# A change to a kernel

A Trainium2 kernel in raw Bass. Each change is traced through the code before it is run; then its result is given, and at the end why.

## The inputs

The reference program's inputs, by name, type and shape:

~~~text
r_bottom_output: float32 [2048, 128]
ids: int32 [2048, 26]
tbl_0: float32 [1000, 128]
tbl_1: float32 [1250, 128]
tbl_2: float32 [1250, 128]
tbl_3: float32 [1250, 128]
tbl_4: float32 [1250, 128]
tbl_5: float32 [1000, 128]
tbl_6: float32 [1250, 128]
tbl_7: float32 [1000, 128]
tbl_8: float32 [1250, 128]
tbl_9: float32 [125000, 128]
tbl_10: float32 [12500, 128]
tbl_11: float32 [1000, 128]
tbl_12: float32 [1250, 128]
tbl_13: float32 [1000, 128]
tbl_14: float32 [1000, 128]
tbl_15: float32 [1000, 128]
tbl_16: float32 [12500, 128]
tbl_17: float32 [1250, 128]
tbl_18: float32 [1000, 128]
tbl_19: float32 [12500, 128]
tbl_20: float32 [1250, 128]
tbl_21: float32 [12500, 128]
tbl_22: float32 [1250, 128]
tbl_23: float32 [1000, 128]
tbl_24: float32 [12500, 128]
tbl_25: float32 [1000, 128]
W_top1: float32 [479, 512]
b_top1: float32 [512]
W_top2: float32 [512, 256]
b_top2: float32 [256]
W_top3: float32 [256, 1]
~~~

## The kernel

This version passes the check below.

~~~python
from contextlib import ExitStack
import numpy as np
import concourse.bass as bass
from concourse import mybir
F32 = mybir.dt.float32
F16 = mybir.dt.float16
BF16 = mybir.dt.bfloat16
I32 = mybir.dt.int32
ALU = mybir.AluOpType
ACT = mybir.ActivationFunctionType
P = 128
BATCH = 2048
D = 128
NTAB = 26
NF = NTAB + 1
FP = 32
TILES = BATCH // P
TB = 2
BLOCKS = TILES // TB
NB = TB * P
S = 4
Q = P // S
QB = TB * Q
UQ = 16
UNITS = Q // UQ
K = (NF - 1) // 2
FC = 9
PC = FC * K
NC = NF // FC
GW = NF + K
H1, H2 = 512, 256
V = 1000
VP = 125
VC = V // VP
SPLIT = 3
PICKABLE = [0, 5, 7, 11, 13, 14, 15]
TABLE_AT = [f for f in range(NTAB) if f not in PICKABLE] + PICKABLE
X = len(PICKABLE)
X0 = NF - X
FIRST_PICK = [X0 + 1, X0]
ORDER = [0] + [f + 1 for f in TABLE_AT]
def cut(start, sizes, end):
    out = []
    for n in sizes:
        out.append(range(start, start + n))
        start += n
    assert start == end
    return out
ROWS = [cut(0, [4, 4, 4, 4, 4, 1], FIRST_PICK[0]), cut(0, [4, 4, 4, 4, 3, 1], FIRST_PICK[1])]
PICKS = [cut(FIRST_PICK[0], [2, 2, 2], NF), cut(FIRST_PICK[1], [3, 2, 2], NF)]
NR, NP = 6, 3
CUT_ORDER = list(range(1, X)) + [0]
STEPS = [("pick", 0, 0), ("gram", 1, 0), ("rows", 0, 0), ("gram", 1, 1), ("rows", 0, 1), ("pick", 0, 1),
         ("rows", 0, 2), ("pick", 0, 2), ("rows", 0, 3), ("pick", 1, 0), ("rows", 0, 4), ("rows", 0, 5),
         ("pick", 1, 1), ("gram", 0, 0), ("rows", 1, 0), ("gram", 0, 1), ("rows", 1, 1), ("dense", 1),
         ("rows", 1, 2), ("pick", 1, 2), ("rows", 1, 3), ("dense", 2), ("rows", 1, 4), ("rows", 1, 5), ("dense", 3)]
LAST_STEPS = [("pick", 0, 0), ("gram", 1, 0), ("rows", 0, 0), ("gram", 1, 1), ("rows", 0, 1), ("pick", 0, 1),
              ("rows", 0, 2), ("pick", 0, 2), ("rows", 0, 3), ("pick", 1, 0), ("rows", 0, 4), ("rows", 0, 5),
              ("pick", 1, 1), ("gram", 0, 0), ("gram", 0, 1), ("rows", 1, 0), ("rows", 1, 1), ("dense", 1),
              ("bottom", 0), ("rows", 1, 2), ("pick", 1, 2), ("dense", 2), ("rows", 1, 3), ("dense", 3),
              ("dense", 1, 0), ("rows", 1, 4), ("dense", 2, 0), ("dense", 3, 0), ("rows", 1, 5)]
GROUP_AT = {step: n for n, step in enumerate(s for s in STEPS if s[0] in ("pick", "rows"))}
GROUPS = len(GROUP_AT)
RING = 3
assert GROUPS % RING == 0
assert list(GROUP_AT) == [s for s in LAST_STEPS if s[0] in ("pick", "rows")]
ROWS_END = [GROUP_AT["rows", t, NR - 1] + 1 for t in range(TB)]
PICKS_END = [max(GROUP_AT["pick", t, g] for g in range(NP)) + 1 for t in range(TB)]
TILE_START = [min(n for s, n in GROUP_AT.items() if s[1] == t) for t in range(TB)]
TILE_END = [max(n for s, n in GROUP_AT.items() if s[1] == t) + 1 for t in range(TB)]
MLP = 7
RUNS = BLOCKS + 1
SP_SAMPLES, POOL_SAMPLES = range(0, 3), range(3, S)
def pair_rows():
    rows = []
    for f in range(NF):
        for k in range(1, K + 1):
            a, b = sorted((ORDER[f], ORDER[(f + k) % NF]))
            rows.append(a * NF - a * (a + 1) // 2 + b - a - 1)
    return rows
def wait(eng, sem, value):
    if isinstance(value, int) and value <= 0:
        return
    eng.wait_ge(sem, value)
def tower(nc, bottom, idx_rows, idx_cols, tables, w1p, w1b, b1, w2, b2, w3, consts, out):
    with ExitStack() as ctx:
        def sb(name, shape, dt=F32):
            return ctx.enter_context(nc.sbuf_tensor(name, shape, dt))
        def sem(name):
            return ctx.enter_context(nc.semaphore(name))
        const = sb("const", [P, P + VC])
        ident = const[:, 0:P]
        w1p_sb = sb("w1p_sb", [PC, NC, H1])
        w1b_sb = sb("w1b_sb", [P, H1])
        w2_sb = sb("w2_sb", [P, H1 // P, H2])
        w3_sb = sb("w3_sb", [P, H2 // P])
        b1_sb = sb("b1_sb", [P, H1 // P])
        b2_sb = sb("b2_sb", [P, H2 // P])
        parts = sb("parts", [VP, X, SPLIT, VC, D], BF16)
        raw = [sb(f"raw{n}", [VP, VC, D]) for n in range(2)]
        idx = [sb(f"idx{t}", [P, FIRST_PICK[0] - 1], I32) for t in range(TB)]
        rows = [sb(f"rows{t}", [P, FIRST_PICK[t], D]) for t in range(TB)]
        ids32 = [sb(f"ids32_{t}", [P, X * P], I32) for t in range(TB)]
        ids16 = [sb(f"ids16_{t}", [P, X * P], F16) for t in range(TB)]
        onehot = [sb(f"onehot{t}", [VP, VC, X * P], BF16) for t in range(TB)]
        feat = [sb(f"feat{t}", [P, Q, S, FP]) for t in range(TB)]
        gram = sb("gram", [P, NF, QB])
        gram_last = gram[:, :, :].rearrange("p g q -> p (g q)").rearrange("p (t g q) -> p t g q", t=TB, g=NF)
        pairs = sb("pairs", [PC, NC, S, QB])
        pairs_last = pairs[:, :, :, :].rearrange("p c s q -> p (c s q)")\
            .rearrange("p (t c s q) -> p t c s q", t=TB, c=NC, s=S)
        botT = sb("botT", [P, S, TB, Q])
        h1 = sb("h1", [P, H1 // P, NB])
        h2 = sb("h2", [P, H2 // P, NB])
        y = sb("y", [1, BLOCKS, NB])
        scratch = nc.dram_tensor("scratch", (BLOCKS - 1, P, GW, QB), F32, kind="Internal").ap()
        scratch_last = nc.dram_tensor("scratch_last", (TB, P, GW, Q), F32, kind="Internal").ap()
        turn_ps = ctx.enter_context(nc.psum_tensor("turn_ps", [P, RING, 4, P], F32))
        gram_ps = ctx.enter_context(nc.psum_tensor("gram_ps", [P, 2, 512], F32))
        mlp_ps = ctx.enter_context(nc.psum_tensor("mlp_ps", [P, 2, 2, NB], F32))
        const_in = sem("const_in")
        weights_in = sem("weights_in")
        raw_in = [sem(f"raw_in{n}") for n in range(2)]
        split = sem("split")
        part_lo = sem("part_lo")
        pad_zero = sem("pad_zero")
        idx_in = [sem(f"idx_in{t}") for t in range(TB)]
        bottom_in = [sem(f"bottom_in{t}") for t in range(TB)]
        ids_in = [sem(f"ids_in{t}") for t in range(TB)]
        gathered = [[sem(f"gathered{t}_{k}") for k in range(NR)] for t in range(TB)]
        tile_open = sem("tile_open")
        group_done = sem("group_done")
        group_out = sem("group_out")
        ids_fp16 = sem("ids_fp16")
        onehot_done = sem("onehot_done")
        unit_done = sem("unit_done")
        unit_out = sem("unit_out")
        gram_stored = sem("gram_stored")
        pairs_in = [sem(f"pairs_in{c}") for c in range(NC)]
        pairs_in_pool = [sem(f"pairs_in_pool{c}") for c in range(NC)]
        bot_done = sem("bot_done")
        mlp_done = sem("mlp_done")
        mlp_out = sem("mlp_out")
        y_stored = sem("y_stored")
        block = ctx.enter_context(nc.Block())
        def pair_rows_of(scratch_of, c, s):
            flat = scratch_of[s * FP:(s + 1) * FP, :, :].rearrange("f g q -> (f g) q")
            at = FC * c * (GW + 1) + 1
            return flat[at:at + FC * (GW + 1), :].rearrange("(f g) n -> f g n", g=GW + 1)[:, 0:K, :]
        @block.sync
        def _(sp):
            def load_ids(b, t):
                T = TB * b + t
                wait(sp, ids_fp16, T - 1)
                sp.dma_start(ids32[t][:, :], idx_cols[T].to_broadcast((P, X * P))).then_inc(ids_in[t], 16)
            def load_tile(b, t):
                T = TB * b + t
                wait(sp, group_done, GROUPS * (b - 1) + ROWS_END[t])
                sp.dma_start(idx[t][:, :], idx_rows[T]).then_inc(idx_in[t], 16)
                sp.dma_start(rows[t][:, 0, :], bottom[T]).then_inc(bottom_in[t], 16)
            def store_gram(units, gram_of, scratch_of):
                sp.wait_ge(unit_out, units)
                sp.dma_start(scratch_of[:, 0:NF, :], gram_of).then_inc(gram_stored, 16)
                sp.dma_start(scratch_of[:, NF:GW, :], gram_of[:, 0:K, :]).then_inc(gram_stored, 16)
            def load_pairs(run, pairs_of, scratch_of, samples=range(S)):
                sp.wait_ge(gram_stored, 2 * 16 * (run + 1))
                sp.wait_ge(bot_done, min(run, BLOCKS - 1) + 1 if isinstance(run, int) else run + 1)
                for c in range(NC):
                    for s in samples:
                        sp.dma_start(pairs_of(c, s), pair_rows_of(scratch_of, c, s)).then_inc(pairs_in[c], 16)
            def store_block(b):
                store_gram(TB * UNITS * (b + 1), gram[:, :, :], scratch[b])
            def load_block(b):
                load_pairs(b, lambda c, s: pairs[:, c, s, :], scratch[b])
            def store_y(blocks, samples, runs):
                sp.wait_ge(mlp_out, MLP * runs)
                sp.dma_start(out[:, blocks, samples], y[:, blocks, samples]).then_inc(y_stored, 16)
            def load_raw(n):
                wait(sp, part_lo, n - 1)
                sp.dma_start(raw[n % 2][:, :, :], tables[PICKABLE[CUT_ORDER[n]]].rearrange("(c p) d -> p c d", p=VP))\
                    .then_inc(raw_in[n % 2], 16)
            load_tile(0, 0)
            load_ids(0, 0)
            sp.dma_start(const[:, :], consts).then_inc(const_in, 16)
            load_raw(0)
            load_raw(1)
            load_tile(0, 1)
            load_ids(0, 1)
            for n in range(2, X):
                load_raw(n)
            for dst, src in ((w1p_sb, w1p), (w1b_sb, w1b), (w2_sb, w2), (w3_sb, w3), (b1_sb, b1), (b2_sb, b2)):
                sp.dma_start(dst[:], src).then_inc(weights_in, 16)
            load_ids(1, 0)
            load_tile(1, 0)
            with sp.Fori(1, BLOCKS - 1) as i:
                load_ids(i, 1)
                load_tile(i, 1)
                store_block(i - 1)
                load_ids(i + 1, 0)
                load_block(i - 1)
                load_tile(i + 1, 0)
            load_ids(BLOCKS - 1, 1)
            load_tile(BLOCKS - 1, 1)
            store_block(BLOCKS - 2)
            load_block(BLOCKS - 2)
            for t in range(TB):
                store_gram(TB * UNITS * (BLOCKS - 1) + UNITS * (t + 1), gram_last[:, t, :, :], scratch_last[t])
                load_pairs(BLOCKS - 1 + t, lambda c, s: pairs_last[:, t, c, s, :], scratch_last[t],
                           range(S) if t == 0 else SP_SAMPLES)
            store_y(slice(0, BLOCKS - 1), slice(0, NB), BLOCKS - 1)
            store_y(slice(BLOCKS - 1, BLOCKS), slice(0, P), BLOCKS)
            store_y(slice(BLOCKS - 1, BLOCKS), slice(P, NB), RUNS)
            sp.wait_ge(y_stored, 16 * 3)
        @block.gpsimd
        def _(pool):
            def gather_tile(b, t):
                pool.wait_ge(idx_in[t], 16 * (b + 1))
                wait(pool, group_done, GROUPS * (b - 1) + ROWS_END[t])
                pool.sem_inc(tile_open, 1)
                for k, group in enumerate(ROWS[t]):
                    for j in group:
                        if j == 0:
                            continue
                        pool.indirect_dma_start(
                            rows[t][:, j, :], None, tables[TABLE_AT[j - 1]],
                            bass.IndirectOffsetOnAxis(ap=idx[t][:, j - 1:j], axis=0)).then_inc(gathered[t][k], 16)
            for t in range(TB):
                gather_tile(0, t)
            with pool.Fori(1, BLOCKS) as i:
                for t in range(TB):
                    gather_tile(i, t)
            pool.wait_ge(gram_stored, 2 * 16 * RUNS)
            pool.wait_ge(bot_done, BLOCKS)
            for c in range(NC):
                for s in POOL_SAMPLES:
                    pool.dma_start(pairs_last[:, TB - 1, c, s, :], pair_rows_of(scratch_last[TB - 1], c, s))\
                        .then_inc(pairs_in_pool[c], 16)
        @block.tensor
        def _(pe):
            def group_slot(b, n):
                wait(pe, group_out, GROUPS * b + n - RING + 1)
            def turn_rows(b, t, k):
                n = GROUP_AT["rows", t, k]
                group_slot(b, n)
                if k == 0:
                    pe.wait_ge(bottom_in[t], 16 * (b + 1))
                loads = len([j for j in ROWS[t][k] if j])
                pe.wait_ge(gathered[t][k], 16 * loads * (b + 1))
                for a, j in enumerate(ROWS[t][k]):
                    last = pe.transpose(turn_ps[:, n % RING, a, :], rows[t][:, j, :], ident)
                last.then_inc(group_done, 1)
            def pick_rows(b, t, g):
                n = GROUP_AT["pick", t, g]
                group_slot(b, n)
                pe.wait_ge(onehot_done, TB * b + t + 1)
                for a, j in enumerate(PICKS[t][g]):
                    x = j - X0
                    if isinstance(b, int) and b == 0:
                        pe.wait_ge(part_lo, CUT_ORDER.index(x) + 1)
                    for c in range(VC):
                        for m in range(SPLIT):
                            last = pe.matmul(turn_ps[:, n % RING, a, :], parts[:, x, m, c, :],
                                             onehot[t][:, c, x * P:(x + 1) * P],
                                             start=(c == 0 and m == 0), stop=(c == VC - 1 and m == SPLIT - 1))
                last.then_inc(group_done, 1)
            def gram_unit(b, t, u):
                T = TB * b + t
                if u == 0:
                    pe.wait_ge(group_out, GROUPS * b + TILE_END[t])
                wait(pe, unit_out, UNITS * T + u - 1)
                for r in range(UQ):
                    for s in range(S):
                        last = pe.matmul(gram_ps[s * FP:(s + 1) * FP, u % 2, r * NF:(r + 1) * NF],
                                         feat[t][:, u * UQ + r, s, :], feat[t][:, u * UQ + r, s, 0:NF],
                                         start=(r == 0), stop=True, skip_group_check=True)
                last.then_inc(unit_done, 1)
            def dense(run, layer, t=None):
                n = NB if t is None else P
                if layer == 1:
                    pe.wait_ge(bot_done, run + 1)
                    if t is not None:
                        pe.wait_ge(mlp_out, MLP * run)
                    if isinstance(run, int) and run == 0:
                        pe.wait_ge(weights_in, 16 * 6)
                    bot = botT[:, :, :, :].rearrange("d s t q -> d (s t q)") if t is None else botT[:, :, t, :]
                    for j in range(4):
                        pe.matmul(mlp_ps[:, j // 2, j % 2, 0:n], w1b_sb[:, j * P:(j + 1) * P], bot,
                                  start=(j % 2 == 0), stop=False, skip_group_check=True)
                    for c in range(NC):
                        samples = len(SP_SAMPLES) if t == TB - 1 else S
                        pe.wait_ge(pairs_in[c], 16 * S * run + 16 * samples)
                        if t == TB - 1:
                            pe.wait_ge(pairs_in_pool[c], 16 * len(POOL_SAMPLES))
                        chunk = pairs[:, c, :, :] if t is None else pairs_last[:, t, c, :, :]
                        for j in range(4):
                            last = pe.matmul(mlp_ps[:, j // 2, j % 2, 0:n], w1p_sb[:, c, j * P:(j + 1) * P],
                                             chunk.rearrange("p s q -> p (s q)"),
                                             start=False, stop=(c == NC - 1), skip_group_check=True)
                            if c == NC - 1:
                                last.then_inc(mlp_done, 1)
                elif layer == 2:
                    for j in range(2):
                        for c in range(4):
                            if j == 0:
                                pe.wait_ge(mlp_out, MLP * run + max(2, c + 1))
                            last = pe.matmul(mlp_ps[:, j, 0, 0:n], w2_sb[:, c, j * P:(j + 1) * P], h1[:, c, 0:n],
                                             start=(c == 0), stop=(c == 3))
                        last.then_inc(mlp_done, 1)
                else:
                    for c in range(2):
                        pe.wait_ge(mlp_out, MLP * run + 5 + c)
                        last = pe.matmul(mlp_ps[0:1, 0, 0, 0:n], w3_sb[:, c:c + 1], h2[:, c, 0:n],
                                         start=(c == 0), stop=(c == 1))
                    last.then_inc(mlp_done, 1)
            def first_block():
                for kind, *step in STEPS:
                    if kind == "pick":
                        pick_rows(0, *step)
                    elif kind == "rows":
                        turn_rows(0, *step)
                    elif kind == "gram" and step[0] == 0:
                        gram_unit(0, *step)
            def block_steps(b, steps):
                for kind, *step in steps:
                    if kind == "pick":
                        pick_rows(b, *step)
                    elif kind == "rows":
                        turn_rows(b, *step)
                    elif kind == "gram":
                        gram_unit(b - step[0], *step)
                    elif kind == "dense" and len(step) == 1:
                        dense(b - 1, *step)
                    elif kind == "dense":
                        dense(b, *step)
            pe.wait_ge(const_in, 16)
            pe.wait_ge(pad_zero, TB)
            first_block()
            with pe.Fori(1, BLOCKS - 1) as i:
                block_steps(i, STEPS)
            block_steps(BLOCKS - 1, LAST_STEPS)
            for u in range(UNITS):
                gram_unit(BLOCKS - 1, 1, u)
            for layer in (1, 2, 3):
                dense(RUNS - 1, layer, 1)
        @block.scalar
        def _(act):
            def group_copy(b, kind, t, k):
                n = GROUP_AT[kind, t, k]
                group = ROWS[t][k] if kind == "rows" else PICKS[t][k]
                act.wait_ge(group_done, GROUPS * b + n + 1)
                if n == TILE_START[t]:
                    wait(act, unit_done, UNITS * (TB * (b - 1) + t + 1))
                    wait(act, bot_done, b)
                act.activation(feat[t][:, :, :, group.start:group.stop].rearrange("d q s f -> d f s q"),
                               turn_ps[:, n % RING, 0:len(group), :].rearrange("d f (s q) -> d f s q", s=S),
                               ACT.Copy).then_inc(group_out, 1)
            def bottom_copy(run, groups, tiles):
                act.wait_ge(group_out, groups)
                for t in tiles:
                    last = act.activation(botT[:, :, t, :], feat[t][:, :, :, 0].rearrange("d q s -> d s q"), ACT.Copy)
                last.then_inc(bot_done, 1)
            def dense_copy(run, layer, t=None):
                n = NB if t is None else P
                for j in {1: range(4), 2: range(4, 6), 3: range(6, 7)}[layer]:
                    act.wait_ge(mlp_done, MLP * run + (j // 2 * 2 + 2 if layer == 1 else j + 1))
                    if layer == 1:
                        last = act.activation(h1[:, j, 0:n], mlp_ps[:, j // 2, j % 2, 0:n], ACT.Relu,
                                              bias=b1_sb[:, j:j + 1])
                    elif layer == 2:
                        last = act.activation(h2[:, j - 4, 0:n], mlp_ps[:, j - 4, 0, 0:n], ACT.Relu,
                                              bias=b2_sb[:, j - 4:j - 3])
                    elif t is None:
                        last = act.activation(y[0:1, run, :].rearrange("p (t s q) -> p s t q", s=S, t=TB),
                                              mlp_ps[0:1, 0, 0, :].rearrange("p (s t q) -> p s t q", s=S, t=TB),
                                              ACT.Copy)
                    else:
                        last = act.activation(y[0:1, BLOCKS - 1, t * P:(t + 1) * P], mlp_ps[0:1, 0, 0, 0:P], ACT.Copy)
                    last.then_inc(mlp_out, 1)
            def first_block():
                for kind, *step in STEPS:
                    if kind in ("pick", "rows"):
                        group_copy(0, kind, *step)
                bottom_copy(0, GROUPS, range(TB))
            def block_steps(b, steps):
                for kind, *step in steps:
                    if kind in ("pick", "rows"):
                        group_copy(b, kind, *step)
                    elif kind == "dense" and len(step) == 1:
                        dense_copy(b - 1, *step)
                    elif kind == "dense":
                        dense_copy(b, *step)
                    elif kind == "bottom":
                        bottom_copy(b, GROUPS * b + TILE_END[0], (0,))
            first_block()
            act.wait_ge(weights_in, 16 * 6)
            with act.Fori(1, BLOCKS - 1) as i:
                block_steps(i, STEPS)
                bottom_copy(i, GROUPS * (i + 1), range(TB))
            block_steps(BLOCKS - 1, LAST_STEPS)
            bottom_copy(RUNS - 1, GROUPS * BLOCKS, (1,))
            for layer in (1, 2, 3):
                dense_copy(RUNS - 1, layer, 1)
        @block.vector
        def _(dve):
            def onehots(b, t):
                dve.wait_ge(ids_in[t], 16 * (b + 1))
                dve.tensor_copy(ids16[t][:, :], ids32[t][:, :]).then_inc(ids_fp16, 1)
                dve.wait_ge(ids_fp16, TB * b + t + 1)
                wait(dve, group_done, GROUPS * (b - 1) + PICKS_END[t])
                cols = slice((FIRST_PICK[t] - X0) * P, X * P)
                for c in range(VC):
                    last = dve.tensor_scalar(onehot[t][:, c, cols], ids16[t][0:VP, cols], const[0:VP, P + c:P + c + 1],
                                             None, ALU.is_equal)
                last.then_inc(onehot_done, 1)
            def gram_copy(T, t, gram_of):
                if t == 0:
                    wait(dve, gram_stored, 16 * T)
                for u in range(UNITS):
                    dve.wait_ge(unit_done, UNITS * T + u + 1)
                    dve.tensor_copy(gram_of[:, :, u * UQ:(u + 1) * UQ].rearrange("p g q -> p q g"),
                                    gram_ps[:, u % 2, 0:UQ * NF].rearrange("p (q g) -> p q g", g=NF))\
                       .then_inc(unit_out, 1)
            for t in range(TB):
                dve.memset(feat[t][:, :, :, NF:FP], 0.0).then_inc(pad_zero, 1)
            dve.wait_ge(const_in, 16)
            onehots(0, 0)
            for n, x in enumerate(CUT_ORDER):
                whole = raw[n % 2]
                dve.wait_ge(raw_in[n % 2], 16 * (n // 2 + 1))
                dve.tensor_copy(parts[:, x, 0, :, :], whole[:, :, :]).then_inc(split, 1)
                dve.wait_ge(split, 3 * n + 1)
                dve.tensor_tensor(whole[:, :, :], whole[:, :, :], parts[:, x, 0, :, :], ALU.subtract)\
                   .then_inc(split, 1)
                dve.wait_ge(split, 3 * n + 2)
                dve.tensor_copy(parts[:, x, 1, :, :], whole[:, :, :]).then_inc(split, 1)
                dve.wait_ge(split, 3 * n + 3)
                dve.tensor_tensor(parts[:, x, 2, :, :], whole[:, :, :], parts[:, x, 1, :, :], ALU.subtract)\
                   .then_inc(part_lo, 1)
            onehots(0, 1)
            gram_copy(0, 0, gram[:, :, 0:Q])
            with dve.Fori(1, BLOCKS - 1) as i:
                onehots(i, 0)
                gram_copy(2 * i - 1, 1, gram[:, :, Q:QB])
                onehots(i, 1)
                gram_copy(2 * i, 0, gram[:, :, 0:Q])
            onehots(BLOCKS - 1, 0)
            gram_copy(TILES - 3, 1, gram[:, :, Q:QB])
            onehots(BLOCKS - 1, 1)
            for t in range(TB):
                gram_copy(TILES - TB + t, t, gram_last[:, t, :, :])
def kernel(**inputs):
    import concourse.bacc as bacc
    from concourse.bass_utils import run_bass_kernel_spmd
    nc = bacc.Bacc("TRN2", target_bir_lowering=False, num_devices=1)
    arrays = {}
    def given(name, a):
        a = np.ascontiguousarray(a)
        arrays[name] = a
        return nc.dram_tensor(name, a.shape, mybir.dt.from_np(a.dtype), kind="ExternalInput").ap()
    ids = np.asarray(inputs["ids"])
    w1 = np.asarray(inputs["W_top1"])
    npairs = NF * K
    bottom = given("bottom", np.asarray(inputs["r_bottom_output"]).reshape(TILES, P, D))
    idx_rows = given("idx_rows", ids[:, TABLE_AT[:FIRST_PICK[0] - 1]].reshape(TILES, P, FIRST_PICK[0] - 1))
    idx_cols = given("idx_cols", ids[:, PICKABLE].reshape(TILES, P, X).transpose(0, 2, 1).reshape(TILES, 1, X * P))
    tables = [given(f"tbl_{f}", inputs[f"tbl_{f}"]) for f in range(NTAB)]
    w1p = given("w1p", w1[pair_rows()].reshape(NC, PC, H1).transpose(1, 0, 2))
    w1b = given("w1b", w1[npairs:])
    b1 = given("b1", np.asarray(inputs["b_top1"]).reshape(H1 // P, P).T)
    w2 = given("w2", np.asarray(inputs["W_top2"]).reshape(H1 // P, P, H2).transpose(1, 0, 2))
    b2 = given("b2", np.asarray(inputs["b_top2"]).reshape(H2 // P, P).T)
    w3 = given("w3", np.asarray(inputs["W_top3"]).reshape(H2 // P, P).T)
    consts = np.zeros((P, P + VC), np.float32)
    consts[:, 0:P] = np.eye(P)
    consts[:, P:] = np.arange(P)[:, None] + VP * np.arange(VC)[None, :]
    consts = given("consts", consts)
    out = nc.dram_tensor("out", (1, BLOCKS, NB), F32, kind="ExternalOutput").ap()
    tower(nc, bottom, idx_rows, idx_cols, tables, w1p, w1b, b1, w2, b2, w3, consts, out)
    r = run_bass_kernel_spmd(nc, [arrays], core_ids=[0])
    return r.results[0]["out"].reshape(BATCH, 1)
~~~

## The check

Each version is built for the chip and then run in the instruction-level simulator with its race detector on. The run must end, and the outputs must be finite and agree with the reference within bounds. A version can fail by a data race, a semaphore race, a deadlock, NaN or inf, wrong values, a read of memory that it has not written, or a refusal by the build. The simulator fills memory that was never written with NaN and refuses most reads of bytes that still belong to an earlier tile.

## Change 1, to the kernel above

~~~diff
--- before.py
+++ after.py
@@ -4,7 +4,7 @@
 from concourse import mybir
 F32 = mybir.dt.float32
 F16 = mybir.dt.float16
-BF16 = mybir.dt.bfloat16
+F32R = mybir.dt.float32r
 I32 = mybir.dt.int32
 ALU = mybir.AluOpType
 ACT = mybir.ActivationFunctionType
@@ -32,12 +32,11 @@
 V = 1000
 VP = 125
 VC = V // VP
-SPLIT = 3
-PICKABLE = [0, 5, 7, 11, 13, 14, 15]
-TABLE_AT = [f for f in range(NTAB) if f not in PICKABLE] + PICKABLE
-X = len(PICKABLE)
-X0 = NF - X
-FIRST_PICK = [X0 + 1, X0]
+SPLIT = 2
+PICKED = [0, 5, 7, 11, 13, 14, 15]
+X = len(PICKED)
+TABLE_AT = [f for f in range(NTAB) if f not in PICKED] + PICKED
+R = NF - X
 ORDER = [0] + [f + 1 for f in TABLE_AT]
 def cut(start, sizes, end):
     out = []
@@ -46,28 +45,22 @@
         start += n
     assert start == end
     return out
-ROWS = [cut(0, [4, 4, 4, 4, 4, 1], FIRST_PICK[0]), cut(0, [4, 4, 4, 4, 3, 1], FIRST_PICK[1])]
-PICKS = [cut(FIRST_PICK[0], [2, 2, 2], NF), cut(FIRST_PICK[1], [3, 2, 2], NF)]
-NR, NP = 6, 3
-CUT_ORDER = list(range(1, X)) + [0]
-STEPS = [("pick", 0, 0), ("gram", 1, 0), ("rows", 0, 0), ("gram", 1, 1), ("rows", 0, 1), ("pick", 0, 1),
-         ("rows", 0, 2), ("pick", 0, 2), ("rows", 0, 3), ("pick", 1, 0), ("rows", 0, 4), ("rows", 0, 5),
-         ("pick", 1, 1), ("gram", 0, 0), ("rows", 1, 0), ("gram", 0, 1), ("rows", 1, 1), ("dense", 1),
-         ("rows", 1, 2), ("pick", 1, 2), ("rows", 1, 3), ("dense", 2), ("rows", 1, 4), ("rows", 1, 5), ("dense", 3)]
-LAST_STEPS = [("pick", 0, 0), ("gram", 1, 0), ("rows", 0, 0), ("gram", 1, 1), ("rows", 0, 1), ("pick", 0, 1),
-              ("rows", 0, 2), ("pick", 0, 2), ("rows", 0, 3), ("pick", 1, 0), ("rows", 0, 4), ("rows", 0, 5),
-              ("pick", 1, 1), ("gram", 0, 0), ("gram", 0, 1), ("rows", 1, 0), ("rows", 1, 1), ("dense", 1),
-              ("bottom", 0), ("rows", 1, 2), ("pick", 1, 2), ("dense", 2), ("rows", 1, 3), ("dense", 3),
-              ("dense", 1, 0), ("rows", 1, 4), ("dense", 2, 0), ("dense", 3, 0), ("rows", 1, 5)]
+ROWS = cut(0, [4, 4, 4, 4, 3, 1], R)
+PICKS = cut(R, [2, 2, 2, 1], NF)
+NR, NP = len(ROWS), len(PICKS)
+HOT = 2
+assert NP % HOT == 0
+STEPS = [("gram", 1, 0), ("rows", 0, 0), ("gram", 1, 1), ("pick", 0), ("rows", 0, 1), ("pick", 1),
+         ("rows", 0, 2), ("pick", 2), ("rows", 0, 3), ("pick", 3), ("rows", 0, 4), ("rows", 0, 5),
+         ("dense", 1), ("gram", 0, 0), ("rows", 1, 0), ("gram", 0, 1), ("rows", 1, 1),
+         ("rows", 1, 2), ("dense", 2), ("rows", 1, 3), ("rows", 1, 4), ("rows", 1, 5), ("dense", 3)]
 GROUP_AT = {step: n for n, step in enumerate(s for s in STEPS if s[0] in ("pick", "rows"))}
 GROUPS = len(GROUP_AT)
-RING = 3
+RING = 4
 assert GROUPS % RING == 0
-assert list(GROUP_AT) == [s for s in LAST_STEPS if s[0] in ("pick", "rows")]
+FEAT_START = [min(GROUP_AT["rows", t, 0], GROUP_AT["pick", 0]) for t in range(TB)]
+FEAT_END = [max(GROUP_AT["rows", t, NR - 1], GROUP_AT["pick", NP - 1]) + 1 for t in range(TB)]
 ROWS_END = [GROUP_AT["rows", t, NR - 1] + 1 for t in range(TB)]
-PICKS_END = [max(GROUP_AT["pick", t, g] for g in range(NP)) + 1 for t in range(TB)]
-TILE_START = [min(n for s, n in GROUP_AT.items() if s[1] == t) for t in range(TB)]
-TILE_END = [max(n for s, n in GROUP_AT.items() if s[1] == t) + 1 for t in range(TB)]
 MLP = 7
 RUNS = BLOCKS + 1
 SP_SAMPLES, POOL_SAMPLES = range(0, 3), range(3, S)
@@ -96,14 +89,14 @@
         w3_sb = sb("w3_sb", [P, H2 // P])
         b1_sb = sb("b1_sb", [P, H1 // P])
         b2_sb = sb("b2_sb", [P, H2 // P])
-        parts = sb("parts", [VP, X, SPLIT, VC, D], BF16)
+        parts = sb("parts", [VP, X, SPLIT, VC, D], F32R)
         raw = [sb(f"raw{n}", [VP, VC, D]) for n in range(2)]
-        idx = [sb(f"idx{t}", [P, FIRST_PICK[0] - 1], I32) for t in range(TB)]
-        rows = [sb(f"rows{t}", [P, FIRST_PICK[t], D]) for t in range(TB)]
-        ids32 = [sb(f"ids32_{t}", [P, X * P], I32) for t in range(TB)]
-        ids16 = [sb(f"ids16_{t}", [P, X * P], F16) for t in range(TB)]
-        onehot = [sb(f"onehot{t}", [VP, VC, X * P], BF16) for t in range(TB)]
+        idx = [sb(f"idx{t}", [P, R - 1], I32) for t in range(TB)]
+        rows = [sb(f"rows{t}", [P, R, D]) for t in range(TB)]
         feat = [sb(f"feat{t}", [P, Q, S, FP]) for t in range(TB)]
+        ids32 = sb("ids32", [P, X * NB], I32)
+        ids16 = sb("ids16", [P, X * NB], F16)
+        onehot = [sb(f"onehot{h}", [VP, VC, 2 * NB], F32R) for h in range(HOT)]
         gram = sb("gram", [P, NF, QB])
         gram_last = gram[:, :, :].rearrange("p g q -> p (g q)").rearrange("p (t g q) -> p t g q", t=TB, g=NF)
         pairs = sb("pairs", [PC, NC, S, QB])
@@ -126,7 +119,7 @@
         pad_zero = sem("pad_zero")
         idx_in = [sem(f"idx_in{t}") for t in range(TB)]
         bottom_in = [sem(f"bottom_in{t}") for t in range(TB)]
-        ids_in = [sem(f"ids_in{t}") for t in range(TB)]
+        ids_in = sem("ids_in")
         gathered = [[sem(f"gathered{t}_{k}") for k in range(NR)] for t in range(TB)]
         tile_open = sem("tile_open")
         group_done = sem("group_done")
@@ -137,7 +130,8 @@
         unit_out = sem("unit_out")
         gram_stored = sem("gram_stored")
         pairs_in = [sem(f"pairs_in{c}") for c in range(NC)]
-        pairs_in_pool = [sem(f"pairs_in_pool{c}") for c in range(NC)]
+        last_pairs_in = [sem(f"last_pairs_in{c}") for c in range(NC)]
+        last_pairs_pool = [sem(f"last_pairs_pool{c}") for c in range(NC)]
         bot_done = sem("bot_done")
         mlp_done = sem("mlp_done")
         mlp_out = sem("mlp_out")
@@ -149,10 +143,9 @@
             return flat[at:at + FC * (GW + 1), :].rearrange("(f g) n -> f g n", g=GW + 1)[:, 0:K, :]
         @block.sync
         def _(sp):
-            def load_ids(b, t):
-                T = TB * b + t
-                wait(sp, ids_fp16, T - 1)
-                sp.dma_start(ids32[t][:, :], idx_cols[T].to_broadcast((P, X * P))).then_inc(ids_in[t], 16)
+            def load_ids(b):
+                wait(sp, ids_fp16, b)
+                sp.dma_start(ids32[:, :], idx_cols[b].to_broadcast((P, X * NB))).then_inc(ids_in, 16)
             def load_tile(b, t):
                 T = TB * b + t
                 wait(sp, group_done, GROUPS * (b - 1) + ROWS_END[t])
@@ -162,51 +155,48 @@
                 sp.wait_ge(unit_out, units)
                 sp.dma_start(scratch_of[:, 0:NF, :], gram_of).then_inc(gram_stored, 16)
                 sp.dma_start(scratch_of[:, NF:GW, :], gram_of[:, 0:K, :]).then_inc(gram_stored, 16)
-            def load_pairs(run, pairs_of, scratch_of, samples=range(S)):
+            def load_pairs(run, pairs_of, scratch_of, samples, loaded):
                 sp.wait_ge(gram_stored, 2 * 16 * (run + 1))
                 sp.wait_ge(bot_done, min(run, BLOCKS - 1) + 1 if isinstance(run, int) else run + 1)
                 for c in range(NC):
                     for s in samples:
-                        sp.dma_start(pairs_of(c, s), pair_rows_of(scratch_of, c, s)).then_inc(pairs_in[c], 16)
+                        sp.dma_start(pairs_of(c, s), pair_rows_of(scratch_of, c, s)).then_inc(loaded[c], 16)
             def store_block(b):
                 store_gram(TB * UNITS * (b + 1), gram[:, :, :], scratch[b])
             def load_block(b):
-                load_pairs(b, lambda c, s: pairs[:, c, s, :], scratch[b])
+                load_pairs(b, lambda c, s: pairs[:, c, s, :], scratch[b], range(S), pairs_in)
             def store_y(blocks, samples, runs):
                 sp.wait_ge(mlp_out, MLP * runs)
                 sp.dma_start(out[:, blocks, samples], y[:, blocks, samples]).then_inc(y_stored, 16)
             def load_raw(n):
                 wait(sp, part_lo, n - 1)
-                sp.dma_start(raw[n % 2][:, :, :], tables[PICKABLE[CUT_ORDER[n]]].rearrange("(c p) d -> p c d", p=VP))\
+                sp.dma_start(raw[n % 2][:, :, :], tables[PICKED[n]].rearrange("(c p) d -> p c d", p=VP))\
                     .then_inc(raw_in[n % 2], 16)
             load_tile(0, 0)
-            load_ids(0, 0)
+            load_ids(0)
             sp.dma_start(const[:, :], consts).then_inc(const_in, 16)
             load_raw(0)
             load_raw(1)
             load_tile(0, 1)
-            load_ids(0, 1)
             for n in range(2, X):
                 load_raw(n)
             for dst, src in ((w1p_sb, w1p), (w1b_sb, w1b), (w2_sb, w2), (w3_sb, w3), (b1_sb, b1), (b2_sb, b2)):
                 sp.dma_start(dst[:], src).then_inc(weights_in, 16)
-            load_ids(1, 0)
+            load_ids(1)
             load_tile(1, 0)
             with sp.Fori(1, BLOCKS - 1) as i:
-                load_ids(i, 1)
                 load_tile(i, 1)
                 store_block(i - 1)
-                load_ids(i + 1, 0)
+                load_ids(i + 1)
                 load_block(i - 1)
                 load_tile(i + 1, 0)
-            load_ids(BLOCKS - 1, 1)
             load_tile(BLOCKS - 1, 1)
             store_block(BLOCKS - 2)
             load_block(BLOCKS - 2)
             for t in range(TB):
                 store_gram(TB * UNITS * (BLOCKS - 1) + UNITS * (t + 1), gram_last[:, t, :, :], scratch_last[t])
                 load_pairs(BLOCKS - 1 + t, lambda c, s: pairs_last[:, t, c, s, :], scratch_last[t],
-                           range(S) if t == 0 else SP_SAMPLES)
+                           *((range(S), pairs_in) if t == 0 else (SP_SAMPLES, last_pairs_in)))
             store_y(slice(0, BLOCKS - 1), slice(0, NB), BLOCKS - 1)
             store_y(slice(BLOCKS - 1, BLOCKS), slice(0, P), BLOCKS)
             store_y(slice(BLOCKS - 1, BLOCKS), slice(P, NB), RUNS)
@@ -217,7 +207,7 @@
                 pool.wait_ge(idx_in[t], 16 * (b + 1))
                 wait(pool, group_done, GROUPS * (b - 1) + ROWS_END[t])
                 pool.sem_inc(tile_open, 1)
-                for k, group in enumerate(ROWS[t]):
+                for k, group in enumerate(ROWS):
                     for j in group:
                         if j == 0:
                             continue
@@ -234,7 +224,7 @@
             for c in range(NC):
                 for s in POOL_SAMPLES:
                     pool.dma_start(pairs_last[:, TB - 1, c, s, :], pair_rows_of(scratch_last[TB - 1], c, s))\
-                        .then_inc(pairs_in_pool[c], 16)
+                        .then_inc(last_pairs_pool[c], 16)
         @block.tensor
         def _(pe):
             def group_slot(b, n):
@@ -244,29 +234,29 @@
                 group_slot(b, n)
                 if k == 0:
                     pe.wait_ge(bottom_in[t], 16 * (b + 1))
-                loads = len([j for j in ROWS[t][k] if j])
+                loads = len([j for j in ROWS[k] if j])
                 pe.wait_ge(gathered[t][k], 16 * loads * (b + 1))
-                for a, j in enumerate(ROWS[t][k]):
+                for a, j in enumerate(ROWS[k]):
                     last = pe.transpose(turn_ps[:, n % RING, a, :], rows[t][:, j, :], ident)
                 last.then_inc(group_done, 1)
-            def pick_rows(b, t, g):
-                n = GROUP_AT["pick", t, g]
+            def pick_rows(b, g):
+                n = GROUP_AT["pick", g]
                 group_slot(b, n)
-                pe.wait_ge(onehot_done, TB * b + t + 1)
-                for a, j in enumerate(PICKS[t][g]):
-                    x = j - X0
+                pe.wait_ge(onehot_done, NP * b + g + 1)
+                for a, j in enumerate(PICKS[g]):
+                    x = j - R
                     if isinstance(b, int) and b == 0:
-                        pe.wait_ge(part_lo, CUT_ORDER.index(x) + 1)
+                        pe.wait_ge(part_lo, x + 1)
                     for c in range(VC):
                         for m in range(SPLIT):
-                            last = pe.matmul(turn_ps[:, n % RING, a, :], parts[:, x, m, c, :],
-                                             onehot[t][:, c, x * P:(x + 1) * P],
+                            last = pe.matmul(turn_ps[:, n % RING, 2 * a:2 * a + 2, :], parts[:, x, m, c, :],
+                                             onehot[g % HOT][:, c, a * NB:(a + 1) * NB],
                                              start=(c == 0 and m == 0), stop=(c == VC - 1 and m == SPLIT - 1))
                 last.then_inc(group_done, 1)
             def gram_unit(b, t, u):
                 T = TB * b + t
                 if u == 0:
-                    pe.wait_ge(group_out, GROUPS * b + TILE_END[t])
+                    pe.wait_ge(group_out, GROUPS * b + FEAT_END[t])
                 wait(pe, unit_out, UNITS * T + u - 1)
                 for r in range(UQ):
                     for s in range(S):
@@ -287,10 +277,11 @@
                         pe.matmul(mlp_ps[:, j // 2, j % 2, 0:n], w1b_sb[:, j * P:(j + 1) * P], bot,
                                   start=(j % 2 == 0), stop=False, skip_group_check=True)
                     for c in range(NC):
-                        samples = len(SP_SAMPLES) if t == TB - 1 else S
-                        pe.wait_ge(pairs_in[c], 16 * S * run + 16 * samples)
                         if t == TB - 1:
-                            pe.wait_ge(pairs_in_pool[c], 16 * len(POOL_SAMPLES))
+                            pe.wait_ge(last_pairs_in[c], 16 * len(SP_SAMPLES))
+                            pe.wait_ge(last_pairs_pool[c], 16 * len(POOL_SAMPLES))
+                        else:
+                            pe.wait_ge(pairs_in[c], 16 * S * (run + 1))
                         chunk = pairs[:, c, :, :] if t is None else pairs_last[:, t, c, :, :]
                         for j in range(4):
                             last = pe.matmul(mlp_ps[:, j // 2, j % 2, 0:n], w1p_sb[:, c, j * P:(j + 1) * P],
@@ -328,32 +319,46 @@
                         turn_rows(b, *step)
                     elif kind == "gram":
                         gram_unit(b - step[0], *step)
-                    elif kind == "dense" and len(step) == 1:
+                    elif kind == "dense":
                         dense(b - 1, *step)
-                    elif kind == "dense":
-                        dense(b, *step)
             pe.wait_ge(const_in, 16)
             pe.wait_ge(pad_zero, TB)
             first_block()
             with pe.Fori(1, BLOCKS - 1) as i:
                 block_steps(i, STEPS)
-            block_steps(BLOCKS - 1, LAST_STEPS)
+            block_steps(BLOCKS - 1, STEPS)
             for u in range(UNITS):
                 gram_unit(BLOCKS - 1, 1, u)
-            for layer in (1, 2, 3):
-                dense(RUNS - 1, layer, 1)
+            for t in range(TB):
+                for layer in (1, 2, 3):
+                    dense(BLOCKS - 1 + t, layer, t)
         @block.scalar
         def _(act):
-            def group_copy(b, kind, t, k):
-                n = GROUP_AT[kind, t, k]
-                group = ROWS[t][k] if kind == "rows" else PICKS[t][k]
-                act.wait_ge(group_done, GROUPS * b + n + 1)
-                if n == TILE_START[t]:
+            def feat_free(b, n, t):
+                if n == FEAT_START[t]:
                     wait(act, unit_done, UNITS * (TB * (b - 1) + t + 1))
                     wait(act, bot_done, b)
+            def rows_copy(b, t, k):
+                n, group = GROUP_AT["rows", t, k], ROWS[k]
+                act.wait_ge(group_done, GROUPS * b + n + 1)
+                feat_free(b, n, t)
                 act.activation(feat[t][:, :, :, group.start:group.stop].rearrange("d q s f -> d f s q"),
                                turn_ps[:, n % RING, 0:len(group), :].rearrange("d f (s q) -> d f s q", s=S),
                                ACT.Copy).then_inc(group_out, 1)
+            def picks_copy(b, g):
+                n, group = GROUP_AT["pick", g], PICKS[g]
+                bank = turn_ps[:, n % RING, 0:TB * len(group), :].rearrange("d (f t) n -> d t f n", t=TB)
+                act.wait_ge(group_done, GROUPS * b + n + 1)
+                for t in range(TB):
+                    feat_free(b, n, t)
+                    last = act.activation(feat[t][:, :, :, group.start:group.stop].rearrange("d q s f -> d f s q"),
+                                          bank[:, t, :, :].rearrange("d f (s q) -> d f s q", s=S), ACT.Copy)
+                last.then_inc(group_out, 1)
+            def copy_group(b, kind, step):
+                if kind == "rows":
+                    rows_copy(b, *step)
+                elif kind == "pick":
+                    picks_copy(b, *step)
             def bottom_copy(run, groups, tiles):
                 act.wait_ge(group_out, groups)
                 for t in tiles:
@@ -378,39 +383,42 @@
                     last.then_inc(mlp_out, 1)
             def first_block():
                 for kind, *step in STEPS:
-                    if kind in ("pick", "rows"):
-                        group_copy(0, kind, *step)
+                    copy_group(0, kind, step)
                 bottom_copy(0, GROUPS, range(TB))
             def block_steps(b, steps):
                 for kind, *step in steps:
-                    if kind in ("pick", "rows"):
-                        group_copy(b, kind, *step)
-                    elif kind == "dense" and len(step) == 1:
+                    copy_group(b, kind, step)
+                    if kind == "dense":
                         dense_copy(b - 1, *step)
-                    elif kind == "dense":
-                        dense_copy(b, *step)
-                    elif kind == "bottom":
-                        bottom_copy(b, GROUPS * b + TILE_END[0], (0,))
             first_block()
             act.wait_ge(weights_in, 16 * 6)
             with act.Fori(1, BLOCKS - 1) as i:
                 block_steps(i, STEPS)
                 bottom_copy(i, GROUPS * (i + 1), range(TB))
-            block_steps(BLOCKS - 1, LAST_STEPS)
-            bottom_copy(RUNS - 1, GROUPS * BLOCKS, (1,))
-            for layer in (1, 2, 3):
-                dense_copy(RUNS - 1, layer, 1)
+            block_steps(BLOCKS - 1, STEPS)
+            for t in range(TB):
+                bottom_copy(BLOCKS - 1 + t, GROUPS * BLOCKS, (t,))
+            for t in range(TB):
+                for layer in (1, 2, 3):
+                    dense_copy(BLOCKS - 1 + t, layer, t)
         @block.vector
         def _(dve):
-            def onehots(b, t):
-                dve.wait_ge(ids_in[t], 16 * (b + 1))
-                dve.tensor_copy(ids16[t][:, :], ids32[t][:, :]).then_inc(ids_fp16, 1)
-                dve.wait_ge(ids_fp16, TB * b + t + 1)
-                wait(dve, group_done, GROUPS * (b - 1) + PICKS_END[t])
-                cols = slice((FIRST_PICK[t] - X0) * P, X * P)
+            def ids_convert(b):
+                dve.wait_ge(ids_in, 16 * (b + 1))
+                wait(dve, onehot_done, NP * b)
+                dve.tensor_copy(ids16[:, :], ids32[:, :]).then_inc(ids_fp16, 1)
+            def onehots(b, g):
+                group = PICKS[g]
+                if g == 0:
+                    dve.wait_ge(ids_fp16, b + 1)
+                if g < HOT:
+                    wait(dve, group_done, GROUPS * (b - 1) + GROUP_AT["pick", g + NP - HOT] + 1)
+                else:
+                    dve.wait_ge(group_done, GROUPS * b + GROUP_AT["pick", g - HOT] + 1)
                 for c in range(VC):
-                    last = dve.tensor_scalar(onehot[t][:, c, cols], ids16[t][0:VP, cols], const[0:VP, P + c:P + c + 1],
-                                             None, ALU.is_equal)
+                    last = dve.tensor_scalar(onehot[g % HOT][:, c, 0:len(group) * NB],
+                                             ids16[0:VP, (group.start - R) * NB:(group.stop - R) * NB],
+                                             const[0:VP, P + c:P + c + 1], None, ALU.is_equal)
                 last.then_inc(onehot_done, 1)
             def gram_copy(T, t, gram_of):
                 if t == 0:
@@ -423,29 +431,33 @@
             for t in range(TB):
                 dve.memset(feat[t][:, :, :, NF:FP], 0.0).then_inc(pad_zero, 1)
             dve.wait_ge(const_in, 16)
-            onehots(0, 0)
-            for n, x in enumerate(CUT_ORDER):
+            def cut_table(n):
                 whole = raw[n % 2]
                 dve.wait_ge(raw_in[n % 2], 16 * (n // 2 + 1))
-                dve.tensor_copy(parts[:, x, 0, :, :], whole[:, :, :]).then_inc(split, 1)
-                dve.wait_ge(split, 3 * n + 1)
-                dve.tensor_tensor(whole[:, :, :], whole[:, :, :], parts[:, x, 0, :, :], ALU.subtract)\
-                   .then_inc(split, 1)
-                dve.wait_ge(split, 3 * n + 2)
-                dve.tensor_copy(parts[:, x, 1, :, :], whole[:, :, :]).then_inc(split, 1)
-                dve.wait_ge(split, 3 * n + 3)
-                dve.tensor_tensor(parts[:, x, 2, :, :], whole[:, :, :], parts[:, x, 1, :, :], ALU.subtract)\
+                dve.tensor_copy(parts[:, n, 0, :, :], whole[:, :, :]).then_inc(split, 1)
+                dve.wait_ge(split, n + 1)
+                dve.tensor_tensor(parts[:, n, 1, :, :], whole[:, :, :], parts[:, n, 0, :, :], ALU.subtract)\
                    .then_inc(part_lo, 1)
-            onehots(0, 1)
+            ids_convert(0)
+            for g in range(NP):
+                onehots(0, g)
+                for j in PICKS[g]:
+                    cut_table(j - R)
             gram_copy(0, 0, gram[:, :, 0:Q])
             with dve.Fori(1, BLOCKS - 1) as i:
-                onehots(i, 0)
+                ids_convert(i)
+                for g in range(HOT):
+                    onehots(i, g)
                 gram_copy(2 * i - 1, 1, gram[:, :, Q:QB])
-                onehots(i, 1)
+                for g in range(HOT, NP):
+                    onehots(i, g)
                 gram_copy(2 * i, 0, gram[:, :, 0:Q])
-            onehots(BLOCKS - 1, 0)
+            ids_convert(BLOCKS - 1)
+            for g in range(HOT):
+                onehots(BLOCKS - 1, g)
             gram_copy(TILES - 3, 1, gram[:, :, Q:QB])
-            onehots(BLOCKS - 1, 1)
+            for g in range(HOT, NP):
+                onehots(BLOCKS - 1, g)
             for t in range(TB):
                 gram_copy(TILES - TB + t, t, gram_last[:, t, :, :])
 def kernel(**inputs):
@@ -461,8 +473,8 @@
     w1 = np.asarray(inputs["W_top1"])
     npairs = NF * K
     bottom = given("bottom", np.asarray(inputs["r_bottom_output"]).reshape(TILES, P, D))
-    idx_rows = given("idx_rows", ids[:, TABLE_AT[:FIRST_PICK[0] - 1]].reshape(TILES, P, FIRST_PICK[0] - 1))
-    idx_cols = given("idx_cols", ids[:, PICKABLE].reshape(TILES, P, X).transpose(0, 2, 1).reshape(TILES, 1, X * P))
+    idx_rows = given("idx_rows", ids[:, TABLE_AT[:R - 1]].reshape(TILES, P, R - 1))
+    idx_cols = given("idx_cols", ids[:, PICKED].reshape(BLOCKS, NB, X).transpose(0, 2, 1).reshape(BLOCKS, 1, X * NB))
     tables = [given(f"tbl_{f}", inputs[f"tbl_{f}"]) for f in range(NTAB)]
     w1p = given("w1p", w1[pair_rows()].reshape(NC, PC, H1).transpose(1, 0, 2))
     w1b = given("w1b", w1[npairs:])
~~~

### Trace

1. Inventory, in diff order.
 - Constants: BF16 becomes F32R. SPLIT goes 3 to 2. PICKED, R=20, one ROWS and one PICKS list. HOT=2, one STEPS list, RING=4, FEAT_START and FEAT_END.
 - Buffers: `parts` and `onehot` are F32R. `ids32` and `ids16` are one per block. `rows` has 20 columns.
 - Semaphores: one `ids_in`; `last_pairs_in` and `last_pairs_pool` are new.
 - SP: `load_ids(b)`, `load_pairs(..., loaded)`.
 - PE: 256-column picks, a changed dense wait, tail after STEPS.
 - ACT: `feat_free`, `picks_copy`, new tail.
 - DVE: `ids_convert`, `onehots(b, g)`, `cut_table`.
 - Host: `idx_rows`, `idx_cols` reshaped.

2. Space. SBUF bytes per partition: const 544, weights 6144+2048+4096+32, parts 7·2·8·128·4=57344, raw 8192, idx 152, rows 20480, feat 32768, ids32 7168, ids16 3584, onehot 2·8·512·4=32768, gram 6912, pairs 3072, botT 1024, h1 4096, h2 2048, y 8192. The total is 200664, against about 212992 usable. PSUM: turn 4 banks, gram 2, mlp 2, which is exactly 8.

3. Tables. ROWS sums to 4·4+3+1=20=R and PICKS to 7. Group numbers are rows(0,0)=0, pick0=1, rows(0,1)=2, pick1=3, rows(0,2)=4, pick2=5, rows(0,3)=6, pick3=7, rows(0,4)=8, rows(0,5)=9, rows(1,·)=10..15. GROUPS=16 and 16%4=0. FEAT_START=[0,1], FEAT_END=[10,16], ROWS_END=[10,16].

4. Values. Feature R+n is table TABLE_AT[19+n]=PICKED[n], and `load_raw(n)` loads that table. `idx_cols[b]` is X by NB, so `(group.start - R) * NB` selects the right ids. Matmul a writes `2 * a:2 * a + 2`, tile t at 2a+t, and `"d (f t) n -> d t f n"` undoes it. The output is 2x128 against a 256-column moving operand; the passing `botT[:, :, t, :]` operand already gives 4x32 against 128 columns, so differing dims of one count are accepted. Each output lies in one 2 KiB bank. The second matmul group's start clears bits of the first group's columns, but that group is finished, and the clear leaves data alone.

5. Operands. Is float32r legal? `parts` and `onehot` are both F32R, written by DVE ops with that output dtype, so stationary and moving agree. No separate weight load is coded. Precision: hi is the rounded value and lo is the rounded remainder from `whole - parts[:, n, 0]`; two pieces recover most of fp32. A one-hot 1.0 is exact. The Trainium skill does not say how many bits float32r keeps, so a small doubt remains. Ids below 1000 are exact in fp16.

6. First trip, DVE against PE. `ids_convert(0)` needs ids_in 16. `onehots(0,0)` and `(0,1)` have negative waits, skipped. Cuts 0,1 follow g=0 and 2,3 follow g=1. `onehots(0,2)` waits group_done 2, i.e. rows(0,0) and pick0; pick0 needs onehot_done 1 and part_lo 2, both reached. `onehots(0,3)` waits group_done 4; pick1 needs part_lo 4, reached. `load_raw(n)` waits part_lo n-1, so cut n-2 has released its buffer. The chain moves. Inside `cut_table` the subtraction waits split n+1, which closes the same-engine read.

7. Middle trip, b=3. Does `onehots(3,0)` overwrite a buffer in use? It waits 32+5+1=38, pick2 of block 2, the last reader of buffer 0; g=1 waits 40, pick3. g=2 waits 50 (pick0) and g=3 waits 52 (pick1). DVE places `gram_copy(5,1)` before g=2: it needs unit_done 12, produced by gram(1,0) and gram(1,1), which PE issues around rows(0,0) and before pick0. gram(1,1) needs unit_out 10, copied by the preceding trip. No cycle.

8. Ids. `ids_convert(3)` waits onehot_done 12, all readers of block 2, before rewriting ids16; `onehots(3,0)` waits ids_fp16 4. `load_ids(4)` waits ids_fp16 4 before rewriting ids32. Only one load is outstanding per wait on ids_in, so no count is shared.

9. Does the early pick copy damage feat[1], still read by the preceding block's gram? At n=1 `feat_free(b, n, 1)` waits unit_done 2·(2(b-1)+2)=4b, both units of the old tile 1, and bot_done b. Tile 0 at n=0 waits 4b-2. PE issues gram(1,1) before pick0, so the wait is reachable. One increment after two activations is covered: the ScalarE queue is strict FIFO and an engine-attached increment marks completion.

10. Ring. PE group n waits group_out 16b+n-3, so group n-4 has left that bank. ACT and PE walk the same STEPS order, and different slots are different banks.

11. Dense moved before gram(0,0). dense(b-1,1) needs pairs of run b-1: SP stores after unit_out 4b, supplied by `gram_copy(2b-1,1)`, then passes `load_ids(b+1)` at ids_fp16 b+1, already given by `ids_convert(b)`. `load_tile(i,1)` needs 16i. Nothing needs a later step. `load_block` is held by bot_done run+1, after the earlier dense copies. Is PE ordered after the weights inside the loop, where `run` is not an int? Before dense(0,1), rows(0,5) waits group_out 16+9-3=22; ACT exceeds 16 only after `act.wait_ge(weights_in, 16 * 6)`. Ordered.

12. Tail. ACT runs bottom copies 7 and 8, making bot_done 8 and 9; dense(7) and dense(8) wait 8 and 9. pairs_in reaches 64·8 and t=0 waits exactly that. t=1 waits 48 on last_pairs_in and 16 on last_pairs_pool, three SP loads and one Pool load. Both sets of loads follow bot_done 8, after dense_copy(6), so pairs_last may overlay pairs. SP's run 8 store needs unit_out 32; PE issues gram(7,1,u) before the dense tail. `gram_copy(14,0)` waits gram_stored 224, seven blocks stored. dense(8) waits mlp_out 56.

13. Forecast. No fault stands after the checks. The riskiest new access is the pick copy into feat[1] at group 1, closed by the unit_done 4b wait in `feat_free`. What remains is float32r acceptance and accuracy, and neither shows a failure in the printed lines. The version is expected to pass.

Verdict before the run: it passes the check (chance of passing: 84 in 100).

### Result

The version passed the check.

## Why change 1 passed

A near version failed with a semaphore race:

~~~text
SemaphoreRace: SP (I-253) increments semaphore 132:pairs_in0 from 512 to 528 and is not ordered after PE (I-2054)'s wait for it >= 512, which can be met by SP (I-236) (incremented it to 464), SP (I-237) (incremented it to 480), SP (I-238) (incremented it to 496), SP (I-239) (incremented it to 512) and also by SP (I-237) (incremented it to 480), SP (I-238) (incremented it to 496), SP (I-239) (incremented it to 512) and this update: on hardware the wait may pass after either.
~~~

From that version to this one (the hunks that bear on the fault; one other is left out):

~~~diff
--- before.py
+++ after.py
@@ -131,5 +131,6 @@
         gram_stored = sem("gram_stored")
         pairs_in = [sem(f"pairs_in{c}") for c in range(NC)]
-        pairs_in_pool = [sem(f"pairs_in_pool{c}") for c in range(NC)]
+        last_pairs_in = [sem(f"last_pairs_in{c}") for c in range(NC)]
+        last_pairs_pool = [sem(f"last_pairs_pool{c}") for c in range(NC)]
         bot_done = sem("bot_done")
         mlp_done = sem("mlp_done")
@@ -155,14 +156,14 @@
                 sp.dma_start(scratch_of[:, 0:NF, :], gram_of).then_inc(gram_stored, 16)
                 sp.dma_start(scratch_of[:, NF:GW, :], gram_of[:, 0:K, :]).then_inc(gram_stored, 16)
-            def load_pairs(run, pairs_of, scratch_of, samples=range(S)):
+            def load_pairs(run, pairs_of, scratch_of, samples, loaded):
                 sp.wait_ge(gram_stored, 2 * 16 * (run + 1))
                 sp.wait_ge(bot_done, min(run, BLOCKS - 1) + 1 if isinstance(run, int) else run + 1)
                 for c in range(NC):
                     for s in samples:
-                        sp.dma_start(pairs_of(c, s), pair_rows_of(scratch_of, c, s)).then_inc(pairs_in[c], 16)
+                        sp.dma_start(pairs_of(c, s), pair_rows_of(scratch_of, c, s)).then_inc(loaded[c], 16)
             def store_block(b):
                 store_gram(TB * UNITS * (b + 1), gram[:, :, :], scratch[b])
             def load_block(b):
-                load_pairs(b, lambda c, s: pairs[:, c, s, :], scratch[b])
+                load_pairs(b, lambda c, s: pairs[:, c, s, :], scratch[b], range(S), pairs_in)
             def store_y(blocks, samples, runs):
                 sp.wait_ge(mlp_out, MLP * runs)
@@ -196,5 +197,5 @@
                 store_gram(TB * UNITS * (BLOCKS - 1) + UNITS * (t + 1), gram_last[:, t, :, :], scratch_last[t])
                 load_pairs(BLOCKS - 1 + t, lambda c, s: pairs_last[:, t, c, s, :], scratch_last[t],
-                           range(S) if t == 0 else SP_SAMPLES)
+                           *((range(S), pairs_in) if t == 0 else (SP_SAMPLES, last_pairs_in)))
             store_y(slice(0, BLOCKS - 1), slice(0, NB), BLOCKS - 1)
             store_y(slice(BLOCKS - 1, BLOCKS), slice(0, P), BLOCKS)
@@ -277,8 +278,9 @@
                                   start=(j % 2 == 0), stop=False, skip_group_check=True)
                     for c in range(NC):
-                        samples = len(SP_SAMPLES) if t == TB - 1 else S
-                        pe.wait_ge(pairs_in[c], 16 * S * run + 16 * samples)
                         if t == TB - 1:
-                            pe.wait_ge(pairs_in_pool[c], 16 * len(POOL_SAMPLES))
+                            pe.wait_ge(last_pairs_in[c], 16 * len(SP_SAMPLES))
+                            pe.wait_ge(last_pairs_pool[c], 16 * len(POOL_SAMPLES))
+                        else:
+                            pe.wait_ge(pairs_in[c], 16 * S * (run + 1))
                         chunk = pairs[:, c, :, :] if t is None else pairs_last[:, t, c, :, :]
                         for j in range(4):
~~~

The weak place is the tail of the last block. The change drops `LAST_STEPS`, so PE now issues `gram_unit(BLOCKS - 1, 1, u)` before any of the tail `dense` calls. SP's run 8 loads wait for `unit_out` 32, `gram_stored` 288 and `bot_done` 8; none of these follows PE's run 7 wait for 16·4·8 = 512 on `pairs_in`, or the run 7 increments that this wait counts.

The near version sent run 8's loads to the same semaphore. The message shows it: SP (I-253) takes `pairs_in0` from 512 to 528, ordered neither after PE (I-2054)'s wait nor after the increments that it counts, so that increment could stand in for I-236, the first of run 7's four. The rule is the message's. The Trainium skill's DMA page gives the chip side: with two DMAs in flight on one semaphore, a wait can pass before the earlier data has landed.

Here `(SP_SAMPLES, last_pairs_in)` gives run 8 its own semaphore, waited on with `pe.wait_ge(last_pairs_in[c], 16 * len(SP_SAMPLES))`, so nothing raises `pairs_in` past 512. Between earlier runs `bot_done` run+1 orders the loads after the previous dense. The kernel before the change could share `pairs_in` because `("dense", 1, 0)` stood in `LAST_STEPS`, ahead of the tile 1 gram that releases run 8's store.

The trace in hindsight. The forecast was right. Step 12 comes nearest to deciding it: it gives 512 for `pairs_in`, 48 and 16 for the two new semaphores, and notes that PE issues gram(7,1,u) before the dense tail. It does not join these facts: it never asks whether run 8's increments could meet run 7's wait, which is why `last_pairs_in` exists. Step 13 therefore names the feat[1] copy as the riskiest access, not the tail. Step 5 left float32r acceptance and accuracy open; the run settles both for the build and the simulator, while a run on a chip is not run.

To carry over. When a tail is reordered so that a consumer's wait moves behind the work that releases the next DMA loads, check whether those loads still increment the semaphore that the wait counts on, or have their own, or are ordered after the increments that the wait counts.
